# A change to a kernel

A Trainium2 kernel in raw Bass. Each change is traced through the code before it is run; then its result is given, and at the end why.

## The inputs

From the reference program:

~~~python
kernel_name = 'mk_recurrent_d1_jaxref_r8_604d7a'
~~~

The reference program's inputs, by name, type and shape:

~~~text
L0_attn_x: float32 [4, 1024, 128]
L0_attn_ln1_w: float32 [6, 128]
L0_attn_ln1_b: float32 [6, 128]
L0_attn_wq: float32 [6, 128, 128]
L0_attn_wk: float32 [6, 128, 128]
L0_attn_wv: float32 [6, 128, 128]
L0_attn_wo: float32 [6, 128, 128]
L0_attn_bo: float32 [6, 128]
L0_attn_ln2_w: float32 [6, 128]
L0_attn_ln2_b: float32 [6, 128]
L0_attn_w1: float32 [6, 128, 512]
L0_attn_w2: float32 [6, 512, 128]
L0_ffn_router_w: float32 [8, 128]
L0_ffn_router_b: float32 [8]
L0_ffn_expert_w: float32 [8, 128, 128]
L0_ffn_expert_b: float32 [8, 128]
~~~

## The kernel

This version passes the check below. Parts that the changes do not touch are left out, as marked.

~~~python
from contextlib import ExitStack
import concourse.bass as bass
from concourse import mybir
ALU = mybir.AluOpType
ACT = mybir.ActivationFunctionType
AX_X = mybir.AxisListType.X
F32 = mybir.dt.float32
F32R = mybir.dt.float32r
I32 = mybir.dt.int32
EPS = 1e-5
SLOPE = 0.01
def build_program(nc, x_in, ln_params, wq, wk, wv, wo, bo, w1, w2, router_wT, router_b, expert_wT, expert_b, out):
    NBATCH, T, D = x_in.shape
    L = wq.shape[0]
    FF = w1.shape[2]
    E = router_wT.shape[1]
    H = 8
    DH = D // H
    P = 128
    NT = T // P
    HALF = T // 2
    NC = FF // P
    NF = 2 * NC
    assert NBATCH == 4 and D == P and NT == 8 and NC == 4 and E == 8
    with ExitStack() as ctx:
        def sb(name, shape, dt=F32):
            return ctx.enter_context(nc.sbuf_tensor(name, shape, dt))
# ... lines 28 to 31 left out
        psT = ps("psT", [P, T])
        psM = ps("psM", [P, T])
# ... lines 34 to 42 stand in the diff
        wv_all = sb("wv_all", [P, L, D])
        wo_all = sb("wo_all", [P, L, D])
        w1_all = sb("w1_all", [P, L, FF])
        w2_all = sb("w2_all", [P, L, NC, D])
# ... lines 47 to 53 left out
        ident = sb("ident", [P, P])
# ... lines 55 to 64 left out
        rstd = sb("rstd", [P, 2, NT])
        shift = sb("shift", [P, 2, NT])
        xh1 = sb("xh1", [P, 2, T])
        xnT = sb("xnT", [P, T])
# ... lines 69 to 86 left out
        xn2_hi = sb("xn2_hi", [P, T], F32R)
        xn2_lo = sb("xn2_lo", [P, T], F32R)
        hsl = sb("hsl", [P, 2, HALF])
        hid = sb("hid", [P, NC, HALF])
        ewn = sb("ewn", [P, E, D])
        ew_hi = sb("ew_hi", [P, E, D], F32R)
        ew_lo = sb("ew_lo", [P, E, D], F32R)
        rwT = sb("rwT", [P, E])
        rb_bc = sb("rb_bc", [P, E])
        eb_diag = sb("eb_diag", [NT * E, NT, D])
        lg = sb("lg", [P, NT, E])
# ... lines 98 to 122 stand in the diff
                S[name] = sem(name)
            return S[name]
        def wait(eng, name, value):
            if isinstance(value, int) and value <= 0:
                return
            eng.wait_ge(sig(name), value)
        def tile(a, t):
            return a[:, t * P:(t + 1) * P]
# ... lines 131 to 134 left out
        def xb(a, b, lo=0, n=T):
            if isinstance(b, int):
                return a[:, b, lo:lo + n]
            return a[:, :, :].rearrange("p b t -> p (b t)")[:, bass.ds(b * T + lo, n)]
        def of_layer(a, l, lo, n):
# ... lines 140 to 142 left out
            if isinstance(l, int):
                return flat[:, l * w + lo:l * w + lo + n]
            return flat[:, bass.ds(l * w + lo, n)]
        def param(k, l):
# ... lines 147 to 157 stand in the diff
            with eng.Fori(1, L) as l:
# ... lines 159 to 174 left out
        def _(sp):
            sp.dma_start(xraw[:, 0, :], x_in[0].rearrange("(p t) d -> p (t d)", p=P)) \
                .then_inc(sig("x_first_loaded"), 16)
            sp.dma_start(ewn[:, :, :], expert_wT).then_inc(sig("expert_loaded"), 16)
# ... lines 179 to 184 stand in the diff
                sp.dma_start(wv_all[:, l, :], wv[l]).then_inc(sig("attn_loaded"), 16)
                sp.dma_start(wo_all[:, l, :], wo[l]).then_inc(sig("attn_loaded"), 16)
                sp.dma_start(w1_all[:, l, :], w1[l]).then_inc(sig("ffn_loaded"), 16)
                sp.dma_start(w2_all[:, l, :, :], w2[l].rearrange("(p c) d -> p c d", c=NC)) \
                    .then_inc(sig("ffn_loaded"), 16)
            for b in range(NBATCH):
                sp.wait_ge(sig("out_ready"), b + 1)
                sp.dma_start(out[b].rearrange("(p t) d -> p (t d)", p=P), xraw[:, b, :]) \
                    .then_inc(sig("stored"), 16)
            sp.wait_ge(sig("stored"), 16 * NBATCH)
        @block.tensor
        def _(pe):
            def transposes(dst, src):
                for t in range(NT):
                    last = nc.tensor.transpose(tile(dst, t), tile(src, t), ident[:, :])
                return last
            def split_product(dst, hi_w, lo_w, hi_x, lo_x):
                nc.tensor.matmul(dst, hi_w, hi_x, start=True, stop=False)
                nc.tensor.matmul(dst, lo_w, hi_x, start=False, stop=False)
                return nc.tensor.matmul(dst, hi_w, lo_x, start=False, stop=True)
# ... lines 205 to 216 stand in the diff
                pe.wait_ge(sig("pickT_ready"), b + 1)
                wait(pe, "bias_added", 2 * b + half)
                for t in range(4):
# ... lines 220 to 256 stand in the diff
                cols = slice(half * HALF, (half + 1) * HALF)
                split_product(psH[:, i % 2, :], w1_hi[:, c, :], w1_lo[:, c, :], xn2_hi[:, cols], xn2_lo[:, cols]) \
                    .then_inc(sig("h_done"), 1)
# ... lines 260 to 265 stand in the diff
                    last = nc.tensor.matmul(tile(psY, t), tile(hid[:, i % NC, :], t), of_layer(w2_all, l, c * D, D),
                                            start=(c == 0 and t == 0), stop=(c == NC - 1), skip_group_check=True)
                if c == NC - 1:
                    last.then_inc(sig("y_done"), 1)
            def slot(l, j):
# ... lines 271 to 273 left out
                def ffn_step(i):
                    if ffn:
                        if i < NF:
                            if i == 0 and j == 2:
                                pe.wait_ge(sig("w1_staged"), l + 1)
# ... lines 279 to 284 stand in the diff
                    pe.wait_ge(sig("xnT_ready"), n + 1)
                    if j == 0:
                        pe.wait_ge(sig("wkv_staged"), l + 1)
                    for h in (0, 1):
                        last = nc.tensor.matmul(psT[:, h * HALF:(h + 1) * HALF], wk_s[:, :],
                                                xnT[:, h * HALF:(h + 1) * HALF], start=True, stop=True)
                    last.then_inc(sig("k_done"), 1)
                    wait(pe, "x1_added", n)
                    for t in range(NT):
                        last = nc.tensor.matmul(tile(psM, t), tile(xnT, t), of_layer(wq_all, l, 0, D),
                                                start=True, stop=True)
                    last.then_inc(sig("q_done"), 1)
# ... lines 297 to 301 left out
                if attn:
                    pe.wait_ge(sig("expk_ready"), n + 1)
                    transposes(psT, expk).then_inc(sig("tk_done"), 1)
# ... lines 305 to 311 left out
                if attn:
# ... lines 313 to 315 left out
                    for t in range(NT):
                        last = nc.tensor.matmul(psS[:, 0:D], tile(xh1[:, j % 2, :], t), tile(expkT, t),
# ... lines 318 to 332 left out
                if norm2:
# ... lines 334 to 336 left out
                    transposes(psT, xh2).then_inc(sig("t2_done"), 1)
                if attn:
# ... lines 339 to 341 left out
                    for t in range(NT):
                        last = nc.tensor.matmul(tile(psM, t), tile(qsmT, t), mix[:, :], start=True, stop=True)
                    last.then_inc(sig("attn_done"), 1)
                ffn_step(8)
                if norm1_next(l, j):
                    pe.wait_ge(sig("xh1a_ready"), 4 * (n + 2))
                    pe.wait_ge(sig("xh1b_ready"), n + 2)
                    pe.wait_ge(sig("qsmT_ready"), n + 1)
                    wait(pe, "xn2_ready", n)
                    transposes(psT, xh1[:, (j + 1) % 2, :]).then_inc(sig("t1_done"), 1)
                ffn_step(9)
            pe.wait_ge(sig("ffn_loaded"), 16 * 2 * L)
# ... lines 354 to 362 stand in the diff
            slots(pe, slot)
        @block.scalar
        def _(act):
            act.dma_start(rwT[:, :], router_wT).then_inc(sig("router_loaded"), 16)
            act.dma_start(rb_bc[:, :], router_b.rearrange("(a e) -> a e", a=1).broadcast_to([P, E])) \
                .then_inc(sig("router_loaded"), 16)
# ... lines 369 to 412 stand in the diff
                .then_inc(sig("ew_hi_ready"), 1)
# ... lines 414 to 420 stand in the diff
                    last = nc.scalar.activation(gate[:, b, :], gate[:, b, :], ACT.Silu)
                last.then_inc(sig("gate_ready"), 1)
            def slot(l, j):
                (attn, _), (norm2, lm), (ffn, _) = items(l, j)
                n = 4 * l + j
                f = n - 2
                def slope(i):
                    if ffn:
# ... lines 429 to 439 stand in the diff
                        wait(act, "t2_done", n - 1)
                    dst = xh1[:, (j + 1) % 2, :] if norm == 0 else xh2
                    batch = (j + 1) % 4 if norm == 0 else (j - 1) % 4
                    for t in tiles:
                        nc.scalar.activation(tile(dst, t), xb(X, batch, t * P, P), ACT.Identity,
                                             bias=shift[:, norm, t:t + 1], scale=rstd[:, norm, t:t + 1]) \
                            .then_inc(sig(("xh1a_ready", "xh2_ready")[norm]), 1)
# ... lines 447 to 461 left out
                if attn:
                    act.wait_ge(sig("tk_done"), n + 1)
                    nc.scalar.activation(expkT[:, :], psT[:, :], ACT.Copy).then_inc(sig("expkT_ready"), 1)
# ... lines 465 to 474 left out
                if attn:
                    act.wait_ge(sig("tq_done"), n + 1)
                    nc.scalar.activation(qsmT[:, :], psT[:, :], ACT.Copy).then_inc(sig("qsmT_ready"), 1)
                slope(7)
                if norm2:
                    act.wait_ge(sig("t2_done"), n)
                    wait(act, "xn2_lo_ready", 2 * (n - 1))
                    if j == 1:
# ... lines 483 to 497 stand in the diff
            def tile_statistics(norm, name, src, tiles=range(NT)):
                for t in tiles:
                    last = nc.vector.bn_stats(st[:, norm, t, :], src(t))
                last.then_inc(sig(name + "_st"), 1)
            def token_statistics(norm, name, st_count, count):
                dve.wait_ge(sig(name + "_st"), st_count)
                nc.vector.tensor_tensor(negmean[:, norm, :], st[:, norm, :, 1], st[:, norm, :, 4], ALU.add)
                nc.vector.tensor_tensor(sdiff[:, norm, :], st[:, norm, :, 1], st[:, norm, :, 4], ALU.subtract)
                nc.vector.tensor_tensor(sdev[:, norm, :], st[:, norm, :, 2], st[:, norm, :, 5], ALU.add) \
                    .then_inc(sig(name + "_sum"), 1)
                dve.wait_ge(sig(name + "_sum"), count)
                nc.vector.tensor_tensor(sdiff[:, norm, :], sdiff[:, norm, :], sdiff[:, norm, :], ALU.mult)
                nc.vector.tensor_scalar(negmean[:, norm, :], negmean[:, norm, :], -0.5, None, ALU.mult)
                nc.vector.tensor_scalar(sdev[:, norm, :], sdev[:, norm, :], 1.0 / D, EPS, ALU.mult, ALU.add) \
                    .then_inc(sig(name + "_sq"), 1)
                dve.wait_ge(sig(name + "_sq"), count)
# ... lines 514 to 530 stand in the diff
                nc.vector.tensor_tensor(lg[:, :, :], psS[:, 0:NT * E].rearrange("p (t e) -> p t e", e=E),
                                        rb_bc[:, :].unsqueeze(1).broadcast_to([P, NT, E]), ALU.add) \
                    .then_inc(sig("lg_ready"), 1)
                dve.wait_ge(sig("lg_ready"), b + 1)
                nc.vector.tensor_reduce(lmax[:, :], lg[:, :, :], AX_X, ALU.max).then_inc(sig("lmax_ready"), 1)
                dve.wait_ge(sig("lmax_ready"), b + 1)
                nc.vector.tensor_tensor(eq[:, :, :], lg[:, :, :],
                                        lmax[:, :].unsqueeze(2).broadcast_to([P, NT, E]), ALU.is_equal) \
                    .then_inc(sig("eq_ready"), 1)
                nc.vector.tensor_tensor(lg[:, :, :], lg[:, :, :],
                                        lmax[:, :].unsqueeze(2).broadcast_to([P, NT, E]), ALU.subtract) \
                    .then_inc(sig("lsub_ready"), 1)
                dve.wait_ge(sig("eq_ready"), b + 1)
                nc.vector.tensor_tensor(eq[:, :, :], eq[:, :, :],
                                        rank[:, :].unsqueeze(1).broadcast_to([P, NT, E]), ALU.mult) \
                    .then_inc(sig("score_ready"), 1)
                dve.wait_ge(sig("score_ready"), b + 1)
                nc.vector.tensor_reduce(lmax2[:, :], eq[:, :, :], AX_X, ALU.max).then_inc(sig("lmax2_ready"), 1)
                dve.wait_ge(sig("lmax2_ready"), b + 1)
                nc.vector.tensor_tensor(eq[:, :, :], eq[:, :, :],
                                        lmax2[:, :].unsqueeze(2).broadcast_to([P, NT, E]), ALU.is_equal) \
                    .then_inc(sig("first_ready"), 1)
            def pick_weight(b):
                dve.wait_ge(sig("lexp_ready"), b + 1)
                nc.vector.tensor_reduce(lsum[:, :], le[:, :, :], AX_X, ALU.add).then_inc(sig("lsum_ready"), 1)
                dve.wait_ge(sig("lsum_ready"), b + 1)
# ... lines 557 to 611 stand in the diff
            input_variances(0)
            dve.wait_ge(sig("x_loaded"), 16 * (NBATCH - 1))
            input_statistics(1, 0)
# ... lines 615 to 624 left out
            dve.wait_ge(sig("rank_ready"), E)
# ... lines 626 to 646 stand in the diff
                f = n - 2
                par = j % 2
                fbatch = (j - 2) % 4
                nbatch = (j - 1) % 4
                def leaky(i):
                    if ffn:
# ... lines 653 to 658 stand in the diff
                    wait(dve, "xnT_ready", n)
# ... lines 660 to 662 left out
                    nc.vector.tensor_copy(wv_s[:, :], of_layer(wv_all, l, 0, D)).then_inc(sig("wkv_staged"), 1)
# ... lines 664 to 667 left out
                if ffn:
                    dve.wait_ge(sig("xn2_ready"), f + 1)
                    wait(dve, "h_done", NF * f)
                    nc.vector.tensor_copy(xn2_hi[:, :], xn2[:, :]).then_inc(sig("xn2_hi_ready"), 1)
# ... lines 672 to 695 left out
                if attn:
# ... lines 697 to 704 left out
                    if j == 0:
                        dve.wait_ge(sig("bias_done"), l + 1)
                        nc.vector.tensor_copy(bias_row[:, :], psS[:, 0:D]).then_inc(sig("bias_ready"), 1)
                if norm1_next(l, j):
                    wait(dve, "y_added", 2 * (n - 3) + 2)
# ... lines 710 to 717 stand in the diff
                        .then_inc(sig("qsum_ready"), 1)
                leaky(4)
                if attn:
                    dve.wait_ge(sig("qsum_ready"), n + 1)
                    nc.vector.reciprocal(qrec[:, :], qsum[:, :]).then_inc(sig("qrec_ready"), 1)
                    nc.vector.reciprocal(krec[:, :], ksum[:, par:par + 1]).then_inc(sig("krec_ready"), 1)
                    dve.wait_ge(sig("g_done"), n + 1)
# ... lines 725 to 734 left out
                if attn:
                    dve.wait_ge(sig("mix_done"), n + 1)
                    dve.wait_ge(sig("krec_ready"), n + 1)
                    nc.vector.scalar_tensor_tensor(mix[:, :], psS[:, 0:D], krec[:, 0:1], bias_row[:, :],
                                                   ALU.mult, ALU.add).then_inc(sig("mix_ready"), 1)
                if norm1_next(l, j):
                    normalise_rest(n + 1, (j + 1) % 4, (j + 1) % 2)
                leaky(7)
# ... lines 743 to 748 stand in the diff
                        nc.vector.tensor_copy(w1_hi[:, :, :],
# ... lines 750 to 752 left out
            dve.wait_ge(sig("attn_loaded"), 16 * 4 * L)
# ... lines 754 to 762 stand in the diff
            for b in range(NBATCH):
                if b == NBATCH - 1:
# ... lines 765 to 768 left out
        def _(pool):
# ... lines 770 to 781 stand in the diff
                .then_inc(sig("mask_step"), 1)
# ... lines 783 to 786 left out
            for e in range(E):
                nc.gpsimd.memset(rank[:, e:e + 1], float(E - e)).then_inc(sig("rank_ready"), 1)
            def reciprocal_deviations(norm, name, count):
                pool.wait_ge(sig(name + "_var"), count)
                nc.gpsimd.tensor_tensor(rstd[:, norm, :], veps[:, norm, :], minus_half[:, :], ALU.pow) \
                    .then_inc(sig(name + "_rstd"), 1)
# ... lines 793 to 820 stand in the diff
                        cols = slice(h * HALF, (h + 1) * HALF)
                        nc.gpsimd.tensor_tensor(xn2_lo[:, cols], xn2[:, cols], xn2_hi[:, cols].bitcast(F32),
                                                ALU.subtract).then_inc(sig("xn2_lo_ready"), 1)
# ... lines 824 to 847 stand in the diff
                nc.gpsimd.tensor_tensor(xraw[:, b, :], xraw[:, b, :], gate[:, b, :], ALU.add) \
# ... lines 849 to 877 left out
~~~

## The check

Each version is built for the chip and then run in the instruction-level simulator with its race detector on. The run must end, and the outputs must be finite and agree with the reference within bounds. A version can fail by a data race, a semaphore race, a deadlock, NaN or inf, wrong values, a read of memory that it has not written, or a refusal by the build. The simulator fills memory that was never written with NaN and refuses most reads of bytes that still belong to an earlier tile.

## Change 1, to the kernel above

~~~diff
--- before.py
+++ after.py
@@ -34,9 +34,8 @@
         psY = ps("psY", [P, HALF])
         psS = ps("psS", [P, HALF])
         psH = ps("psH", [P, 2, HALF])
-        tokens = sb("tokens", [P, 2 * NBATCH, T])
-        xraw = tokens[:, 0:NBATCH, :]
-        X = tokens[:, NBATCH:, :]
+        xraw = sb("xraw", [P, NBATCH, T])
+        X = sb("X", [P, NBATCH, T])
         gate = sb("gate", [P, NBATCH, T])
         wq_all = sb("wq_all", [P, L, D])
         wk_all = sb("wk_all", [P, L, D])
@@ -98,25 +97,29 @@
         lmax = sb("lmax", [P, NT])
         eq = sb("eq", [P, NT, E])
         lmax2 = sb("lmax2", [P, NT])
-        pick = sb("pick", [P, NT, E])
+        pick = sb("pick", [P, 2, NT, E])
         le = sb("le", [P, NT, E])
         lsum = sb("lsum", [P, NT])
         lrec = sb("lrec", [P, NT])
         pickT = sb("pickT", [NT * E, P])
         NBUF = 4
         ebuf = sb("ebuf", [P, NBUF, E, D])
-        ACT_PRODUCT = (0, 1, 2, 3, 4, 5, 6, 7)
         DVE_SUM = (3, 7)
-        def act_products(t):
-            return sum(u < t for u in ACT_PRODUCT)
-        def dve_products(t):
-            return 2 * t - act_products(t)
-        def dve_sums(t):
-            return sum(u < t for u in DVE_SUM)
-        def pool_sums(t):
-            return t - dve_sums(t)
-        def through(upto, b, t):
-            return upto(NT) * b + upto(t + 1) if t >= 0 else upto(NT) * (b - 1) + upto(NT + t + 1)
+        def expert_tokens(b):
+            return xnT[:, :] if b < NBATCH - 1 else hid[:, 0:2, :].rearrange("p c t -> p (c t)")
+        def expert_bank(b, t, half):
+            if b < 2 and t % 2 == 0:
+                return psM[:, half * HALF:(half + 1) * HALF]
+            return psH[:, half, :]
+        def dve_sums(b, t):
+            return len(DVE_SUM) * b + sum(u <= t for u in DVE_SUM)
+        def pool_sums(b, t):
+            return NT * b + t + 1 - dve_sums(b, t)
+        def summed_before(b, t):
+            b, t = (b, t - NBUF) if t >= NBUF else (b - 1, t - NBUF + NT)
+            return dve_sums(b, t) if t in DVE_SUM else pool_sums(b, t)
+        def in_slot(b):
+            return 0 if b < NBATCH - 1 else 1
         S = {}
         def sig(name):
             if name not in S:
@@ -147,11 +150,6 @@
             if isinstance(l, int):
                 return lnp[:, k, l:l + 1]
             return lnp[:, k, bass.ds(l, 1)]
-        def batches(eng, body):
-            body(0, True)
-            with eng.Fori(1, NBATCH - 1) as b:
-                body(b, True)
-            body(NBATCH - 1, False)
         def slots(eng, slot):
             for j in range(4):
                 slot(0, j)
@@ -179,6 +177,9 @@
             for b in range(1, NBATCH):
                 sp.dma_start(xraw[:, b, :], x_in[b].rearrange("(p t) d -> p (t d)", p=P)) \
                     .then_inc(sig("x_loaded"), 16)
+            sp.wait_ge(sig("eb_zeroed"), 1)
+            for t in range(NT):
+                sp.dma_start(eb_diag[E * t:E * (t + 1), t, :], expert_b).then_inc(sig("eb_loaded"), 16)
             for l in range(L):
                 sp.dma_start(wk_all[:, l, :], wk[l]).then_inc(sig("attn_loaded"), 16)
                 sp.dma_start(wq_all[:, l, :], wq[l]).then_inc(sig("attn_loaded"), 16)
@@ -205,12 +206,14 @@
             def normalised_tiles(b):
                 pe.wait_ge(sig("const_ready"), 5)
                 pe.wait_ge(sig("xh0_ready"), b + 1)
-                transposes(psT, xh1[:, 0, :]).then_inc(sig("t0_done"), 1)
+                wait(pe, "xn0T_ready", b)
+                transposes(psT, xh1[:, in_slot(b), :]).then_inc(sig("t0_done"), 1)
             def logits(b):
                 pe.wait_ge(sig("router_loaded"), 32)
                 pe.wait_ge(sig("xn0T_ready"), b + 1)
+                wait(pe, "lg_ready", b)
                 for t in range(NT):
-                    last = nc.tensor.matmul(psS[:, t * E:(t + 1) * E], tile(xnT, t), rwT[:, :],
+                    last = nc.tensor.matmul(psS[:, t * E:(t + 1) * E], tile(expert_tokens(b), t), rwT[:, :],
                                             start=True, stop=True)
                 last.then_inc(sig("logits_done"), 1)
             def picked_bias(b, half):
@@ -220,37 +223,40 @@
                     last = nc.tensor.matmul(tile(psY, t), pickT[:, :], eb_diag[:, 4 * half + t, :],
                                             start=True, stop=True)
                 last.then_inc(sig("ebias_done"), 1)
-            def expert_batch(b, more):
-                for t in range(NT):
-                    if t % 4 == 0:
-                        pe.wait_ge(sig("xn0_lo_ready"), 2 * b + t // 4 + 1)
-                    bank = (psM[:, :], psH[:, :, :].rearrange("p a b -> p (a b)"))[t % 2]
-                    wait(pe, "picked_dve", through(dve_products, b, t - 2))
-                    wait(pe, "picked_act", through(act_products, b, t - 2))
-                    for h in range(2):
-                        split_product(bank[:, h * HALF:(h + 1) * HALF], tile(xn2_hi, t), tile(xn2_lo, t),
-                                      ew_hi[:, 4 * h:4 * h + 4, :], ew_lo[:, 4 * h:4 * h + 4, :]) \
-                            .then_inc(sig("experts_done"), 1)
-                    if t in (1, 3) and not (isinstance(b, int) and b == 0):
-                        picked_bias(b - 1, t // 2)
-                    if t == 3 and more:
-                        normalised_tiles(b + 1)
-                    if t == 5 and more:
-                        logits(b + 1)
-                    if t == 5:
-                        pe.wait_ge(sig("const_ready"), 5)
-                        wait(pe, "bias_added", 2 * b)
-                        nc.tensor.transpose(psY[0:NT * E, 0:P], pick[:, :, :].rearrange("p t e -> p (t e)"),
-                                            ident[:, :]).then_inc(sig("pickT_done"), 1)
+            def expert_step(b, t):
+                if t % 4 == 0:
+                    pe.wait_ge(sig("xn0_lo_ready"), 2 * b + t // 4 + 1)
+                before = t - 1 if b >= 2 else t - 2
+                for h, picked in enumerate(("picked_dve", "picked_act")):
+                    wait(pe, picked, NT * b + before + 1)
+                    split_product(expert_bank(b, t, h), tile(xn2_hi, t), tile(xn2_lo, t),
+                                  ew_hi[:, 4 * h:4 * h + 4, :], ew_lo[:, 4 * h:4 * h + 4, :]) \
+                        .then_inc(sig("experts_done"), 1)
+                if t in (1, 3) and b > 0:
+                    picked_bias(b - 1, t // 2)
+                if t == 5:
+                    pe.wait_ge(sig("const_ready"), 5)
+                    wait(pe, "bias_added", 2 * b)
+                    nc.tensor.transpose(psY[0:NT * E, 0:P], pick[:, b % 2, :, :].rearrange("p t e -> p (t e)"),
+                                        ident[:, :]).then_inc(sig("pickT_done"), 1)
             normalised_tiles(0)
             logits(0)
             pe.wait_ge(sig("ew_split"), 1)
             pe.wait_ge(sig("eb_loaded"), 16 * NT)
-            batches(pe, expert_batch)
-            for half in range(2):
-                picked_bias(NBATCH - 1, half)
+            for b in range(2):
+                for t in range(NT):
+                    expert_step(b, t)
+                    if t == 3:
+                        normalised_tiles(b + 1)
+                    if t == 5:
+                        logits(b + 1)
+                    if t == 6 and b == 1:
+                        normalised_tiles(3)
+            logits(3)
             def w1_step(f, i):
                 half, c = i // NC, i % NC
+                if isinstance(f, int) and f == 0 and i < 2:
+                    pe.wait_ge(sig(("picked_dve", "picked_act")[i]), NT * NBATCH)
                 if c == 0:
                     pe.wait_ge(sig("xn2_lo_ready"), 2 * f + half + 1)
                 wait(pe, "hid_ready", NF * f + i - 1)
@@ -260,6 +266,8 @@
             def w2_step(f, l, i):
                 c = i % NC
                 pe.wait_ge(sig("hid_ready"), NF * f + i + 1)
+                if isinstance(f, int) and f == 0 and i == 0:
+                    pe.wait_ge(sig("bias_added"), 2 * NBATCH)
                 if c == 0:
                     wait(pe, "y_added", 2 * f + i // NC)
                 for t in range(4):
@@ -279,6 +287,10 @@
                             w1_step(f, i)
                         if i >= 2:
                             w2_step(f, lf, i - 2)
+                    elif attn and i < NT:
+                        expert_step(n + 2, i)
+                    elif attn and n == 1:
+                        picked_bias(NBATCH - 1, i - NT)
                 ffn_step(0)
                 ffn_step(1)
                 if attn:
@@ -354,9 +366,8 @@
             pe.wait_ge(sig("attn_loaded"), 16 * 4 * L)
             pe.wait_ge(sig("param_loaded"), 16 * 2)
             pe.wait_ge(sig("ones_ready"), 1)
-            pe.wait_ge(sig("picked_dve"), NBATCH * dve_products(NT))
-            pe.wait_ge(sig("picked_act"), NBATCH * act_products(NT))
-            pe.wait_ge(sig("bias_added"), 2 * NBATCH)
+            pe.wait_ge(sig("lg_ready"), NBATCH)
+            pe.wait_ge(sig("xn0T_ready"), NBATCH)
             pe.wait_ge(sig("xh1a_ready"), 4)
             pe.wait_ge(sig("xh1b_ready"), 1)
             transposes(psT, xh1[:, 0, :]).then_inc(sig("t1_done"), 1)
@@ -369,44 +380,38 @@
             act.dma_start(lnp[:, :, :], ln_params).then_inc(sig("param_loaded"), 16)
             act.dma_start(bo_row[:, :, :], bo.rearrange("l (a d) -> a l d", a=1)).then_inc(sig("param_loaded"), 16)
             def normalise_input(b, tiles):
+                k = in_slot(b)
                 if tiles.start == 0:
-                    act.wait_ge(sig("ln1_shift"), b + 1)
-                    wait(act, "t0_done", b)
-                    wait(act, "x0_ready", b)
+                    act.wait_ge(sig("in_shift"), b + 1)
+                    if k == 0:
+                        wait(act, "t0_done", b)
+                        wait(act, "x0_ready", b)
                 for t in tiles:
-                    last = nc.scalar.activation(tile(xh1[:, 0, :], t), xb(xraw, b, t * P, P), ACT.Identity,
-                                                bias=shift[:, 0, t:t + 1], scale=rstd[:, 0, t:t + 1])
+                    last = nc.scalar.activation(tile(xh1[:, k, :], t), xb(xraw, b, t * P, P), ACT.Identity,
+                                                bias=shift[:, k, t:t + 1], scale=rstd[:, k, t:t + 1])
                 if tiles.stop == NT:
                     last.then_inc(sig("xh0_ready"), 1)
             def residual_stream(b):
                 act.wait_ge(sig("xh0_ready"), b + 1)
-                nc.scalar.activation(xb(X, b), xh1[:, 0, :], ACT.Copy).then_inc(sig("x0_ready"), 1)
+                nc.scalar.activation(xb(X, b), xh1[:, in_slot(b), :], ACT.Copy).then_inc(sig("x0_ready"), 1)
             def feature_major(b):
                 act.wait_ge(sig("t0_done"), b + 1)
-                wait(act, "xn0_lo_ready", 2 * b)
-                nc.scalar.activation(xnT[:, :], psT[:, :], ACT.Copy).then_inc(sig("xn0T_ready"), 1)
+                if b < NBATCH - 1:
+                    wait(act, "xn0_lo_ready", 2 * b)
+                nc.scalar.activation(expert_tokens(b), psT[:, :], ACT.Copy).then_inc(sig("xn0T_ready"), 1)
             def router_exponentials(b):
                 act.wait_ge(sig("lsub_ready"), b + 1)
                 nc.scalar.activation(le[:, :, :], lg[:, :, :], ACT.Exp).then_inc(sig("lexp_ready"), 1)
-            def expert_batch(b, more):
-                for t in range(NT):
-                    if t in ACT_PRODUCT:
-                        act.wait_ge(sig("experts_done"), 2 * NT * b + 2 * t + 2)
-                        act.wait_ge(sig("pick_ready"), b + 1)
-                        wait(act, "dve_summed", through(dve_sums, b, t - NBUF))
-                        wait(act, "pool_summed", through(pool_sums, b, t - NBUF))
-                        bank = (psM[:, HALF:], psH[:, 1, :])[t % 2]
-                        for e in range(4):
-                            last = nc.scalar.activation(ebuf[:, t % NBUF, 4 + e, :], tile(bank, e), ACT.Copy,
-                                                        scale=pick[:, t, 4 + e:5 + e])
-                        last.then_inc(sig("picked_act"), 1)
-                    if more and t < 3:
-                        normalise_input(b + 1, range(3 * t, min(3 * t + 3, NT)))
-                    if more and t == 4:
-                        feature_major(b + 1)
-                        residual_stream(b + 1)
-                    if more and t == 6:
-                        router_exponentials(b + 1)
+            def expert_step(b, t):
+                act.wait_ge(sig("experts_done"), 2 * NT * b + 2 * t + 2)
+                act.wait_ge(sig("pick_ready"), b + 1)
+                if NT * b + t >= NBUF:
+                    act.wait_ge(sig("dve_summed" if (t - NBUF) % NT in DVE_SUM else "pool_summed"),
+                                summed_before(b, t))
+                for e in range(4):
+                    last = nc.scalar.activation(ebuf[:, t % NBUF, 4 + e, :], tile(expert_bank(b, t, 1), e), ACT.Copy,
+                                                scale=pick[:, b % 2, t, 4 + e:5 + e])
+                last.then_inc(sig("picked_act"), 1)
             normalise_input(0, range(NT))
             act.wait_ge(sig("expert_loaded"), 16)
             nc.scalar.activation(ew_hi[:, :, :], ewn[:, :, :], ACT.Copy) \
@@ -414,7 +419,29 @@
             feature_major(0)
             residual_stream(0)
             router_exponentials(0)
-            batches(act, expert_batch)
+            for b in range(2):
+                for t in range(NT):
+                    expert_step(b, t)
+                    if t < 3:
+                        normalise_input(b + 1, range(3 * t, min(3 * t + 3, NT)))
+                    if t == 4:
+                        feature_major(b + 1)
+                        residual_stream(b + 1)
+                    if t == 5 and b == 1:
+                        normalise_input(3, range(NT))
+                    if t == 6:
+                        router_exponentials(b + 1)
+                    if t == 7 and b == 1:
+                        feature_major(3)
+                        residual_stream(3)
+            act.wait_ge(sig("t0_done"), 3)
+            act.wait_ge(sig("x0_ready"), 3)
+            act.wait_ge(sig("ln1_shift"), 1)
+            for t in range(4):
+                nc.scalar.activation(tile(xh1[:, 0, :], t), xb(X, 0, t * P, P), ACT.Identity,
+                                     bias=shift[:, 0, t:t + 1], scale=rstd[:, 0, t:t + 1]) \
+                    .then_inc(sig("xh1a_ready"), 1)
+            router_exponentials(3)
             def gates():
                 act.wait_ge(sig("bias_added"), 2 * NBATCH)
                 for b in range(NBATCH):
@@ -429,11 +456,13 @@
                         act.wait_ge(sig("h_done"), NF * f + i + 1)
                         nc.scalar.activation(hsl[:, i % 2, :], psH[:, i % 2, :], ACT.Copy, scale=SLOPE) \
                             .then_inc(sig("hsl_ready"), 1)
+                    elif attn:
+                        expert_step(n + 2, i)
                 def normalise(norm, tiles):
                     if not (norm2, norm1_next(l, j))[norm == 0]:
                         return
                     if tiles.start == 0 and norm == 0:
-                        act.wait_ge(sig("ln1_shift"), NBATCH + n + 2)
+                        act.wait_ge(sig("ln1_shift"), n + 2)
                         wait(act, "g_done", n)
                     elif tiles.start == 0:
                         wait(act, "ln2_shift", n)
@@ -483,15 +512,8 @@
                         act.wait_ge(sig("ln2_staged"), l + 1)
                     nc.scalar.activation(xn2[:, :], psT[:, :], ACT.Identity, bias=lns[:, 3:4], scale=lns[:, 2:3]) \
                         .then_inc(sig("xn2_ready"), 1)
-                if isinstance(n, int) and n == 0:
+                if isinstance(n, int) and n == 2:
                     gates()
-            act.wait_ge(sig("t0_done"), NBATCH)
-            act.wait_ge(sig("x0_ready"), NBATCH)
-            act.wait_ge(sig("ln1_shift"), NBATCH + 1)
-            for t in range(4):
-                nc.scalar.activation(tile(xh1[:, 0, :], t), xb(X, 0, t * P, P), ACT.Identity,
-                                     bias=shift[:, 0, t:t + 1], scale=rstd[:, 0, t:t + 1]) \
-                    .then_inc(sig("xh1a_ready"), 1)
             slots(act, slot)
         @block.vector
         def _(dve):
@@ -514,17 +536,19 @@
                 nc.vector.scalar_tensor_tensor(veps[:, norm, :], sdiff[:, norm, :], 0.25, sdev[:, norm, :],
                                                ALU.mult, ALU.add).then_inc(sig(name + "_var"), 1)
             def input_statistics(b, half):
-                tile_statistics(0, "ln1", lambda t: xb(tokens, b, t * P, P), range(4 * half, 4 * half + 4))
+                tile_statistics(in_slot(b), "in", lambda t: xb(xraw, b, t * P, P), range(4 * half, 4 * half + 4))
             def input_variances(b):
-                wait(dve, "ln1_shift", b)
-                token_statistics(0, "ln1", 2 * b + 2, b + 1)
+                if in_slot(b) == 0:
+                    wait(dve, "in_shift", b)
+                token_statistics(in_slot(b), "in", 2 * b + 2, b + 1)
             def split_input(b, half):
                 cols = slice(half * HALF, (half + 1) * HALF)
+                src = expert_tokens(b)
                 wait(dve, "experts_done", 2 * NT * (b - 1) + NT * (half + 1))
                 dve.wait_ge(sig("xn0T_ready"), b + 1)
-                nc.vector.tensor_copy(xn2_hi[:, cols], xnT[:, cols]).then_inc(sig("xn0_hi_ready"), 1)
+                nc.vector.tensor_copy(xn2_hi[:, cols], src[:, cols]).then_inc(sig("xn0_hi_ready"), 1)
                 dve.wait_ge(sig("xn0_hi_ready"), 2 * b + half + 1)
-                nc.vector.tensor_tensor(xn2_lo[:, cols], xnT[:, cols], xn2_hi[:, cols].bitcast(F32),
+                nc.vector.tensor_tensor(xn2_lo[:, cols], src[:, cols], xn2_hi[:, cols].bitcast(F32),
                                         ALU.subtract).then_inc(sig("xn0_lo_ready"), 1)
             def route(b):
                 dve.wait_ge(sig("logits_done"), b + 1)
@@ -557,55 +581,52 @@
                 nc.vector.reciprocal(lrec[:, :], lsum[:, :]).then_inc(sig("lrec_ready"), 1)
                 dve.wait_ge(sig("first_ready"), b + 1)
                 dve.wait_ge(sig("lrec_ready"), b + 1)
-                wait(dve, "pickT_done", b)
-                wait(dve, "picked_act", act_products(NT) * b)
-                nc.vector.tensor_tensor(pick[:, :, :], eq[:, :, :],
+                wait(dve, "pickT_done", b - 1)
+                wait(dve, "picked_act", NT * (b - 1))
+                nc.vector.tensor_tensor(pick[:, b % 2, :, :], eq[:, :, :],
                                         lrec[:, :].unsqueeze(2).broadcast_to([P, NT, E]), ALU.mult) \
                     .then_inc(sig("pick_ready"), 1)
                 dve.wait_ge(sig("pick_ready"), b + 1)
             def add_bias(b, half):
                 dve.wait_ge(sig("ebias_done"), 2 * b + half + 1)
-                wait(dve, "pool_summed", through(pool_sums, b, 4 * half + 3))
-                wait(dve, "dve_summed", through(dve_sums, b, 4 * half + 3))
+                dve.wait_ge(sig("pool_summed"), pool_sums(b, 4 * half + 3))
+                dve.wait_ge(sig("dve_summed"), dve_sums(b, 4 * half + 3))
                 nc.vector.tensor_tensor(xb(gate, b, half * HALF, HALF), xb(gate, b, half * HALF, HALF), psY[:, :],
                                         ALU.add).then_inc(sig("bias_added"), 1)
-            def expert_batch(b, more):
-                for t in range(NT):
-                    for h in range(2):
-                        if h == 1 and t in ACT_PRODUCT:
-                            continue
-                        dve.wait_ge(sig("experts_done"), 2 * NT * b + 2 * t + h + 1)
-                        wait(dve, "dve_summed", through(dve_sums, b, t - NBUF))
-                        wait(dve, "pool_summed", through(pool_sums, b, t - NBUF))
-                        bank = (psM[:, h * HALF:(h + 1) * HALF], psH[:, h, :])[t % 2]
-                        nc.vector.tensor_tensor(
-                            ebuf[:, t % NBUF, 4 * h:4 * h + 4, :],
-                            bank.rearrange("p (e d) -> p e d", d=D),
-                            pick[:, t, 4 * h:4 * h + 4].unsqueeze(2).broadcast_to([P, 4, D]), ALU.mult) \
-                            .then_inc(sig("picked_dve"), 1)
-                    if t in DVE_SUM:
-                        wait(dve, "picked_dve", through(dve_products, b, t))
-                        wait(dve, "picked_act", through(act_products, b, t))
-                        nc.vector.tensor_reduce(xb(gate, b, t * P, P),
-                                                ebuf[:, t % NBUF, :, :].rearrange("p e d -> p d e"), AX_X, ALU.add) \
-                            .then_inc(sig("dve_summed"), 1)
-                    if t in (2, 4) and not (isinstance(b, int) and b == 0):
-                        add_bias(b - 1, t // 2 - 1)
-                    if t == 0:
-                        split_input(b, 1)
-                    if t in (2, 3) and more:
-                        input_statistics(b + 2, t - 2)
-                    if t == 4 and more:
-                        input_variances(b + 2)
-                    if t == 5 and more:
-                        split_input(b + 1, 0)
-                    if t == 6:
-                        dve.wait_ge(sig("pickT_done"), b + 1)
-                        nc.vector.tensor_copy(pickT[:, :], psY[0:NT * E, 0:P]).then_inc(sig("pickT_ready"), 1)
-                        if more:
-                            route(b + 1)
-                if more:
-                    pick_weight(b + 1)
+            def expert_step(b, t):
+                dve.wait_ge(sig("experts_done"), 2 * NT * b + 2 * t + 1)
+                if NT * b + t >= NBUF:
+                    dve.wait_ge(sig("dve_summed" if (t - NBUF) % NT in DVE_SUM else "pool_summed"),
+                                summed_before(b, t))
+                nc.vector.tensor_tensor(
+                    ebuf[:, t % NBUF, 0:4, :],
+                    expert_bank(b, t, 0).rearrange("p (e d) -> p e d", d=D),
+                    pick[:, b % 2, t, 0:4].unsqueeze(2).broadcast_to([P, 4, D]), ALU.mult) \
+                    .then_inc(sig("picked_dve"), 1)
+                if t in DVE_SUM:
+                    dve.wait_ge(sig("picked_dve"), NT * b + t + 1)
+                    dve.wait_ge(sig("picked_act"), NT * b + t + 1)
+                    nc.vector.tensor_reduce(xb(gate, b, t * P, P),
+                                            ebuf[:, t % NBUF, :, :].rearrange("p e d -> p d e"), AX_X, ALU.add) \
+                        .then_inc(sig("dve_summed"), 1)
+                if t in (2, 4) and b > 0:
+                    add_bias(b - 1, t // 2 - 1)
+                if t == 0:
+                    split_input(b, 1)
+                if t == 5 and b < NBATCH - 1:
+                    split_input(b + 1, 0)
+                if t == 6:
+                    dve.wait_ge(sig("pickT_done"), b + 1)
+                    nc.vector.tensor_copy(pickT[:, :], psY[0:NT * E, 0:P]).then_inc(sig("pickT_ready"), 1)
+            def normalise_rest(item, batch, par):
+                dve.wait_ge(sig("ln1_shift"), item + 1)
+                wait(dve, "g_done", item - 1)
+                for t in range(4, 8):
+                    last = nc.vector.tensor_scalar(tile(xh1[:, par, :], t), xb(X, batch, t * P, P),
+                                                   rstd[:, 0, t:t + 1], shift[:, 0, t:t + 1], ALU.mult, ALU.add)
+                last.then_inc(sig("xh1b_ready"), 1)
+            def norm1_half(batch, half):
+                tile_statistics(0, "ln1", lambda t: xb(X, batch, t * P, P), range(4 * half, 4 * half + 4))
             dve.wait_ge(sig("x_first_loaded"), 16)
             input_statistics(0, 0)
             input_statistics(0, 1)
@@ -626,21 +647,32 @@
             dve.wait_ge(sig("router_loaded"), 32)
             route(0)
             pick_weight(0)
-            dve.wait_ge(sig("x0_ready"), 1)
-            batches(dve, expert_batch)
+            for b in range(2):
+                for t in range(NT):
+                    expert_step(b, t)
+                    if b == 0 and t in (2, 3):
+                        input_statistics(2, t - 2)
+                    if b == 0 and t == 4:
+                        input_variances(2)
+                    if b == 1 and t == 1:
+                        input_statistics(3, 0)
+                        input_statistics(3, 1)
+                        input_variances(3)
+                    if b == 1 and t == 4:
+                        dve.wait_ge(sig("in_shift"), 3)
+                        norm1_half(0, 0)
+                        norm1_half(0, 1)
+                        token_statistics(0, "ln1", 2, 1)
+                    if t == 6:
+                        route(b + 1)
+                pick_weight(b + 1)
+            normalise_rest(0, 0, 0)
+            route(3)
+            pick_weight(3)
             def add_y(f, batch, half):
                 dve.wait_ge(sig("y_done"), 2 * f + half + 1)
                 nc.vector.tensor_tensor(xb(X, batch, half * HALF, HALF), xb(X, batch, half * HALF, HALF), psY[:, :],
                                         ALU.add).then_inc(sig("y_added"), 1)
-            def normalise_rest(item, batch, par):
-                dve.wait_ge(sig("ln1_shift"), NBATCH + item + 1)
-                wait(dve, "g_done", item - 1)
-                for t in range(4, 8):
-                    last = nc.vector.tensor_scalar(tile(xh1[:, par, :], t), xb(X, batch, t * P, P),
-                                                   rstd[:, 0, t:t + 1], shift[:, 0, t:t + 1], ALU.mult, ALU.add)
-                last.then_inc(sig("xh1b_ready"), 1)
-            def norm1_half(batch, half):
-                tile_statistics(0, "ln1", lambda t: xb(X, batch, t * P, P), range(4 * half, 4 * half + 4))
             def slot(l, j):
                 (attn, _), (norm2, _), (ffn, lf) = items(l, j)
                 n = 4 * l + j
@@ -653,6 +685,8 @@
                         dve.wait_ge(sig("hsl_ready"), NF * f + i + 1)
                         nc.vector.tensor_tensor(hid[:, i % NC, :], psH[:, i % 2, :], hsl[:, i % 2, :], ALU.max) \
                             .then_inc(sig("hid_ready"), 1)
+                    elif attn:
+                        expert_step(n + 2, i)
                 if attn and j == 0:
                     wait(dve, "k_done", n)
                     wait(dve, "ctx_done", n)
@@ -710,8 +744,8 @@
                     norm1_half((j + 1) % 4, 1)
                 leaky(3)
                 if norm1_next(l, j):
-                    dve.wait_ge(sig("ln1_shift"), NBATCH + n + 1)
-                    token_statistics(0, "ln1", 2 * NBATCH + 2 * n + 4, NBATCH + n + 2)
+                    dve.wait_ge(sig("ln1_shift"), n + 1)
+                    token_statistics(0, "ln1", 2 * n + 4, n + 2)
                 if attn:
                     dve.wait_ge(sig("expq_ready"), n + 1)
                     nc.vector.tensor_reduce(qsum[:, :], by_head(qe[:, :]), AX_X, ALU.add) \
@@ -743,6 +777,9 @@
                 if not isinstance(n, int) or n + 2 < 4 * L:
                     wait(dve, "y_added", 2 * (n - 2) + 1)
                     norm1_half((j + 2) % 4, 0)
+                if isinstance(n, int) and n == 1:
+                    for half in range(2):
+                        add_bias(NBATCH - 1, half)
                 if j == 1:
                     if attn:
                         wait(dve, "h_done", NF * (4 * l))
@@ -754,9 +791,6 @@
             dve.wait_ge(sig("ffn_loaded"), 16 * 2 * L)
             dve.wait_ge(sig("x0_ready"), NBATCH)
             norm1_half(1, 0)
-            normalise_rest(0, 0, 0)
-            for half in range(2):
-                add_bias(NBATCH - 1, half)
             slots(dve, slot)
             add_y(4 * L - 1, 3, 1)
             dve.wait_ge(sig("gate_ready"), 1)
@@ -770,12 +804,10 @@
             nc.gpsimd.memset(ident[:, :], 0.0).then_inc(sig("const_ready"), 1)
             nc.gpsimd.memset(head_mask[:, :], 1.0).then_inc(sig("const_ready"), 1)
             nc.gpsimd.memset(minus_half[:, :], -0.5).then_inc(sig("const_ready"), 1)
-            nc.gpsimd.memset(eb_diag[:, :, :], 0.0).then_inc(sig("const_ready"), 1)
-            pool.wait_ge(sig("const_ready"), 4)
+            nc.gpsimd.memset(eb_diag[:, :, :], 0.0).then_inc(sig("eb_zeroed"), 1)
+            pool.wait_ge(sig("const_ready"), 3)
             nc.gpsimd.affine_select(out=ident[:, :], in_=ident[:, :], compare_op=ALU.not_equal, fill=1.0, base=0,
                                     pattern=[[-1, P]], channel_multiplier=1).then_inc(sig("const_ready"), 1)
-            for t in range(NT):
-                pool.dma_start(eb_diag[E * t:E * (t + 1), t, :], expert_b).then_inc(sig("eb_loaded"), 16)
             by = head_mask[:, :].rearrange("p (g d) -> p g d", d=DH)
             nc.gpsimd.affine_select(out=by, in_=by, compare_op=ALU.is_ge, fill=0.0, base=0,
                                     pattern=[[-DH, H], [0, DH]], channel_multiplier=1) \
@@ -793,28 +825,26 @@
                 pool.wait_ge(sig(name + "_rstd"), count)
                 nc.gpsimd.tensor_tensor(shift[:, norm, :], negmean[:, norm, :], rstd[:, norm, :], ALU.mult) \
                     .then_inc(sig(name + "_shift"), 1)
-            def expert_batch(b, more):
-                for t in range(NT):
-                    if t in DVE_SUM:
-                        continue
-                    wait(pool, "picked_dve", through(dve_products, b, t))
-                    wait(pool, "picked_act", through(act_products, b, t))
-                    a = ebuf[:, t % NBUF, :, :]
-                    nc.gpsimd.tensor_tensor(a[:, 0:4, :], a[:, 0:4, :], a[:, 4:8, :], ALU.add) \
-                        .then_inc(sig("sum4"), 1)
-                    wait(pool, "sum4", through(pool_sums, b, t))
-                    nc.gpsimd.tensor_tensor(a[:, 0:2, :], a[:, 0:2, :], a[:, 2:4, :], ALU.add) \
-                        .then_inc(sig("sum2"), 1)
-                    wait(pool, "sum2", through(pool_sums, b, t))
-                    nc.gpsimd.tensor_tensor(xb(gate, b, t * P, P), a[:, 0, :], a[:, 1, :], ALU.add) \
-                        .then_inc(sig("pool_summed"), 1)
-                    if more and t == 4:
-                        pool.wait_ge(sig("xh0_ready"), b + 2)
-                        reciprocal_deviations(0, "ln1", b + 3)
+            def expert_sum(b, t):
+                pool.wait_ge(sig("picked_dve"), NT * b + t + 1)
+                pool.wait_ge(sig("picked_act"), NT * b + t + 1)
+                a = ebuf[:, t % NBUF, :, :]
+                nc.gpsimd.tensor_tensor(a[:, 0:4, :], a[:, 0:4, :], a[:, 4:8, :], ALU.add) \
+                    .then_inc(sig("sum4"), 1)
+                pool.wait_ge(sig("sum4"), pool_sums(b, t))
+                nc.gpsimd.tensor_tensor(a[:, 0:2, :], a[:, 0:2, :], a[:, 2:4, :], ALU.add) \
+                    .then_inc(sig("sum2"), 1)
+                pool.wait_ge(sig("sum2"), pool_sums(b, t))
+                nc.gpsimd.tensor_tensor(xb(gate, b, t * P, P), a[:, 0, :], a[:, 1, :], ALU.add) \
+                    .then_inc(sig("pool_summed"), 1)
             def slot(l, j):
                 (attn, _), (norm2, _), (ffn, _) = items(l, j)
                 n = 4 * l + j
                 f = n - 2
+                def sums(*tiles):
+                    if attn and not ffn:
+                        for t in tiles:
+                            expert_sum(n + 2, t)
                 if ffn:
                     pool.wait_ge(sig("xn2_hi_ready"), f + 1)
                     for h in range(2):
@@ -824,24 +854,38 @@
                 if norm2:
                     wait(pool, "xh2_ready", NT * (n - 1))
                     reciprocal_deviations(1, "ln2", n)
+                sums(0, 1, 2)
                 if norm1_next(l, j):
                     pool.wait_ge(sig("xh1a_ready"), 4 * (n + 1))
                     pool.wait_ge(sig("xh1b_ready"), n + 1)
-                    reciprocal_deviations(0, "ln1", NBATCH + n + 2)
+                    reciprocal_deviations(0, "ln1", n + 2)
+                sums(4)
                 if attn:
                     pool.wait_ge(sig("qrec_ready"), n + 1)
                     wait(pool, "tq_done", n)
                     nc.gpsimd.tensor_tensor(by_head(qsm[:, :]), by_head(qe[:, :]), over_head(qrec[:, :]), ALU.mult) \
                         .then_inc(sig("qsm_ready"), 1)
+                sums(5, 6)
                 if attn and j == 1:
                     pool.wait_ge(sig("w1_hi_ready"), l + 1)
                     nc.gpsimd.tensor_tensor(w1_lo[:, :, :],
                                             of_layer(w1_all, l, 0, FF).rearrange("p (m c) -> p c m", c=NC),
                                             w1_hi[:, :, :].bitcast(F32), ALU.subtract).then_inc(sig("w1_staged"), 1)
-            reciprocal_deviations(0, "ln1", 1)
+            reciprocal_deviations(0, "in", 1)
             pool.wait_ge(sig("xh0_ready"), 1)
-            reciprocal_deviations(0, "ln1", 2)
-            batches(pool, expert_batch)
+            reciprocal_deviations(0, "in", 2)
+            for b in range(2):
+                for t in range(NT):
+                    if t not in DVE_SUM:
+                        expert_sum(b, t)
+                    if b == 0 and t == 4:
+                        pool.wait_ge(sig("xh0_ready"), 2)
+                        reciprocal_deviations(0, "in", 3)
+                    if b == 1 and t == 1:
+                        reciprocal_deviations(1, "in", 4)
+                    if b == 1 and t == 4:
+                        pool.wait_ge(sig("xh0_ready"), 3)
+                        reciprocal_deviations(0, "ln1", 1)
             slots(pool, slot)
             for b in range(NBATCH):
                 pool.wait_ge(sig("gated"), b + 1)
~~~

### Trace

1. Hunks in order.
- `tokens` splits into `xraw` and `X`.
- `pick` gains a 2-deep axis; the counting helpers become `dve_sums`, `pool_sums`, `summed_before`; `expert_tokens(3)` aliases `hid[:, 0:2]`; `expert_bank` keeps only psH for batches 2 and 3.
- `batches` goes; the eb_diag DMAs move to SP behind `eb_zeroed`.
- PE: experts 0 and 1 stay in front, experts 2 and 3 move into slots n=0 and n=1 through `ffn_step`; waits are added in `w1_step` and `w2_step`.
- ACT and DVE: the same move through `slope` and `leaky`; input statistics use the names "in_*" and rows 0/1; ln1 counts drop NBATCH.
- Pool: `sums(...)` inside the slots; `const_ready` loses the eb_diag increment.

2. Sums and ebuf. `pool_sums(0,4)` = 5-1 = 4, and Pool has then summed 0, 1, 2, 4. `pool_sums(3,7)` = 32-8 = 24 = 4·6. `summed_before(2,3)` gives (1,7), which is in DVE_SUM, value 4; `summed_before(2,0)` gives (1,4), value 10. Both name the last user of that ebuf slot. Pool's slot calls cover tiles 0, 1, 2, 4, 5, 6. These counts agree.

3. Expert banks. For b=1, t=0 (psM), `before` = -2, so the wait is 7, which covers b=0, t=6. For b=2, t=0, `before` = -1, so the wait is 16 on each half: every earlier pick, psM included, is over before slot 0's q matmuls write psM. For f=0, `w1_step` waits for 32 picks per half of psH. No bank is taken too early.

4. psY and pickT. The b=3 transpose at t=5 waits `bias_added` 6, which DVE gives at steps 2 and 4 of b=3. `picked_bias(3,0)` at `ffn_step(8)` waits `pickT_ready` 4, given in `leaky(6)`. `picked_bias(3,1)` waits `bias_added` 7; DVE's add_bias(3,0) comes after `leaky(7)` and needs `ebias_done` 7, which PE gave at step 8. The t1 transposes in between need `xh1b_ready`, issued on DVE before `leaky(7)`. No cycle. `w2_step` at f=0 waits for 8.

5. Preamble. PE's `logits(3)` needs `xn0T_ready` 4, from ACT at b=1, t=7, which needs t0 number 4 (PE, b=1, t=6), which needs `normalise_input(3)` (ACT, t=5), which needs `in_shift` 4 from Pool after tile 1. DVE issues `input_variances(3)` at t=1. The chain runs forward. The removed `x0_ready` 1 wait ahead of DVE's reads of X[0] is covered: `pick_weight(0)` waits `lexp_ready`, an ACT instruction issued after `residual_stream(0)`, and the Trainium skill's ScalarE queue is strict FIFO.

6. `const_ready`. Printed increments are now three memsets and one affine_select, which makes 4, while PE still waits for 5. Does PE hang? The second head_mask select, after "mask_step", is in the left-out lines 783-786. If it increments `const_ready`, as four lines holding a wait and a select suggest, the total is 5 and PE proceeds. If not, PE stops at its first wait. The deciding line is left out, so this stays open.

7. `pick`. `pick_weight(3)` writes half 1 and waits `picked_act` 16 and `pickT_done` 2, both reached before the slots. DVE's own reads are covered by its `picked_dve` 16 wait in `expert_step(1, 7)`. In order.

8. xnT, batch 2. `expert_tokens(2)` is xnT. `split_input(2, 0)` runs at b=1, t=5. `split_input(2, 1)` runs in `expert_step(2, 0)`, now `leaky(0)` of slot 0. It reads xnT columns 512-1023 on DVE. Slot 0 also makes its own xnT: PE waits `xnT_ready` n+1 = 1 before the k matmuls. What keeps that write behind the read?

9. The write's source, t1 of item 0, is issued before the slots, after `lg_ready` 4, `xn0T_ready` 4, `xh1a_ready` 4 and `xh1b_ready` 1. DVE gives `lg_ready` 4 in `route(3)`, before it reaches slot 0. None of the four counts follows `split_input(2, 1)`. The wait that would order them is `xn0_lo_ready` 6, and no printed instruction on the t1 path has it; PE asks for 6 only at `expert_step(2, 4)`.

10. Could expert traffic supply the order? PE runs only steps 0 and 1 ahead of the `xnT_ready` wait. Step 1 waits `picked_dve` 17, the DVE product of t=0, issued before `split_input(2, 1)`. Step 2 waits 18, the first count issued after the split, but step 2 cannot precede `xnT_ready` without a hang. So ACT passing `slope(0)` and `slope(1)` learns nothing of the split.

11. Which engine writes xnT in a slot? The line is left out. All printed readers of psT in the slots (expkT, qsmT, xn2) are ACT, and DVE's staging block waits `xnT_ready` n as for another engine's reader. ACT is the likely writer. The staging printed for DVE stands ahead of anything after `if ffn:`, so a staging wait on ACT would not cover `leaky(0)` either. A DVE writer placed after `leaky(0)`, behind a wait or an explicit drain that covers the split's reads, would close the question.

12. The old arrangement did not need such a wait: every split came before the last experts, and ACT's last products followed them. Batch 3 is safe now: `hid` is rewritten first at slot 2, by DVE behind `hsl_ready` 1, which follows PE's wait for `picked_dve` 32 in `w1_step`, given after `split_input(3, 1)` in slot 1.

13. Remaining: tiles 0-3 of xh1[:, 1] are rewritten by ACT in slot 0 after its own `t0_done` 4 wait. Row 1 of rstd/shift is rewritten in slot 1, behind `xh1a_ready` from slot 0. Growth of `pick` is 256 bytes per partition.

14. Weighing. The strongest finding is the unordered pair on xnT: DVE's second-half split of batch 2 in slot 0 against slot 0's overwrite after t1. The `const_ready` count would stop the run earlier, but probably closes in a left-out line. Both rest partly on unseen code, so a pass keeps real weight. The forecast is a data race on xnT.

Verdict before the run: it fails with a data race (chance of passing: 40 in 100).

### Result

The version deadlocked.

~~~text
DeadlockException: Deadlock detected!
simulate(): machine quiescent with 10 timeline(s) still parked — deadlock:
  The program has branches, so an instruction said to be still to come may never run.
  Core 0: PE is stuck at I-114 (EventSemaphore, just before kernel.py:200): const_ready (Sem109) is 4 and must be >= 5. Everything found on this core that adds to it has run; PL I-4086 (TensorScalarAffineSelect, kernel.py:809) is the last in program order.
  Core 0: SP is stuck at I-103 (DMACopy, kernel.py:193): out_ready (Sem107) is 0 and must be >= 1. PL I-4475 (TensorTensor, kernel.py:892) would add 1, but comes 203 instructions after I-4110, where PL is stuck; 3 more instructions would add to it.
  Core 0: ACT is stuck at I-1995 (Activation, kernel.py:401): t0_done (Sem111) is 0 and must be >= 1. PE I-122 (Matmult, kernel.py:200) would add 1, but comes 8 instructions after I-114, where PE is stuck; 3 more instructions would add to it.
  Core 0: PL is stuck at I-4110 (EventSemaphore, just before kernel.py:832): picked_dve (Sem118) is 0 and must be >= 1. DVE I-2831 (TensorTensor, kernel.py:601) would add 1, but comes 16 instructions after I-2802, where DVE is stuck; 31 mor
~~~

## Trying a fix

Step 6 names the fault and leaves it open. The message closes it: `const_ready` is 4, PE needs 5, and I-4086 at line 809, the `ident` select, is its last increment. The eb_diag memset now increments `eb_zeroed`; both PE waits, including the one in `expert_step`, must ask for 4.

~~~diff
--- before.py
+++ after.py
@@ -205,5 +205,5 @@
                 return nc.tensor.matmul(dst, hi_w, lo_x, start=False, stop=True)
             def normalised_tiles(b):
-                pe.wait_ge(sig("const_ready"), 5)
+                pe.wait_ge(sig("const_ready"), 4)
                 pe.wait_ge(sig("xh0_ready"), b + 1)
                 wait(pe, "xn0T_ready", b)
@@ -236,5 +236,5 @@
                     picked_bias(b - 1, t // 2)
                 if t == 5:
-                    pe.wait_ge(sig("const_ready"), 5)
+                    pe.wait_ge(sig("const_ready"), 4)
                     wait(pe, "bias_added", 2 * b)
                     nc.tensor.transpose(psY[0:NT * E, 0:P], pick[:, b % 2, :, :].rearrange("p t e -> p (t e)"),
~~~

Three memsets and the `ident` select make 4, and the select runs after Pool's wait for 3, so `ident` is complete when PE proceeds. eb_diag stays ordered through `eb_zeroed` and `eb_loaded`. The patch adds no wait. The risk is a fault hidden by the early stop: `split_input(2, 1)` in slot 0 reads xnT on DVE, and no printed wait holds slot 0's rewrite behind it. That weighs nearly as much as a pass. Chance of passing: 42 in 100.

The patched version failed with a data race.

~~~text
RaceCondition: Single-core race (core 0)
WRITE(xnT) without proper synchronization with prior op READ(xnT) which is DVE instruction #166, but this WRITE is only synchronized with DVE instructions through #164.
Prior Instruction I-3062 : DVE TensorCopy wait:S[xn0T_ready]>=3 out=[dt.float32r@xn2_hi_set+512:[[1024, 128], [1, 512]]] in=[dt.float32@xnT_set+512:[[1024, 128], [1, 512]]]  update:S[xn0_hi_ready]++1
Current Instruction I-2168 : ACT Activation wait:S[wkv_staged]>=1 out=[dt.float32@xnT_set:[[1024, 128], [1, 1024]]] in=[dt.float32@psT_set:[[1024, 128], [1, 1024]], dt.float32@lns_set+1:[[4, 128], [1, 1]], dt.float32@lns_set:[[4, 128], [1, 1]], 0] func=ActivationFunctionType.Identity  update:S[xnT_ready]++1
~~~

### A second try, on top of the first

The first fault is gone: PE passes `const_ready` 4, and a race that the early stop hid now shows. It is the pair of steps 8 and 9. I-3062 is the `tensor_copy` of `split_input(2, 1)`, reading xnT from column 512; I-2168 is ACT's write of the whole xnT in slot 0, reading psT. ACT's wait for `wkv_staged` 1 orders it behind DVE #164, while the read is #166. Moving batch 2 into the slots put that split behind the staging. The subtract after the copy reads xnT too, and gives `xn0_lo_ready` 2·2+1+1 = 6. ACT must hold that count before it writes. `feature_major` has the like wait for batches 1 and 2. PE cannot take it before t1: the split follows PE's slot 0 step. Batch 3 splits `hid`, so no second xnT wait is needed.

~~~diff
--- before.py
+++ after.py
@@ -515,4 +515,5 @@
                 if isinstance(n, int) and n == 2:
                     gates()
+            act.wait_ge(sig("xn0_lo_ready"), 6)
             slots(act, slot)
         @block.vector
~~~

Every xnT write of the slots now follows both reads. DVE needs only `experts_done` 33, `pool_summed` 10 and `xn0T_ready` 3 to give 6; PE's slot 0 step asks for 16 picks per half, which ACT gave before this wait. So no cycle shows in printed lines, unless a left-out DVE wait before `leaky(0)` needs ACT. Counts 7 and 8 follow 6 on DVE. A further race in the later slots remains possible, yet a pass is likelier. Chance of passing: 76 in 100.

The patched version passed the check.

The run confirms that `const_ready` 4 and ACT's wait for `xn0_lo_ready` 6 suffice together. The first alone ended in the race on xnT; the second was not tried alone, and no version was run on a chip. The wait cures the race, but it also holds ACT's `expert_step(2, 0)`. "DVE needs only" three counts is false: before slot 0 it also waits for `lexp_ready` 4 and `x0_ready` 4, which ACT gives earlier. Of the 16 picks per half, ACT gave only those of `picked_act`; DVE gave those of `picked_dve`, before the slots.

## Why change 1 failed

A wait above the total of its increments never passes: this comes from the code's arithmetic and the first message. Before the change, four memsets plus the select on ident made exactly 5. A chip would hang too: the Trainium skill's page on debugging hangs names unsatisfiable semaphore waits as a cause.

The second fault's rule: a write over a buffer must be ordered after every earlier read of it on another engine, by waits that cover the last such read on each such engine, directly or through a chain of waits. A count from earlier in the reader's stream does not cover a read issued later.

The trace in hindsight. Step 6 had the right question and the right printed count, but left the answer open and leaned the wrong way: "If it increments `const_ready`, as four lines holding a wait and a select suggest, the total is 5". Nothing supported that increment. The diff speaks against it: the printed increments had already made the full count that PE waited for, and the edit removed one while also lowering Pool's wait from 4 to 3. Step 14 then ranked this below the race.

Step 5 called the preamble chain forward, though its first PE wait could not pass. It also rested the dropped `x0_ready` wait on ACT queue order. The better closing is by semaphores: `normalise_input(1)` waits `x0_ready` 1, Pool waits `xh0_ready` 2, and DVE waits `in_shift` 3 before reading X[0].

The xnT race of steps 8 to 11 was real. The second run reported it once the hang was gone, with ACT as the writer that step 11 called likely and a staging wait that falls short as that step said. The patched version orders the pair and passes. The forecast named a true fault, but not the one that stopped the first run.

To carry over. When a change moves one increment of a shared counting semaphore to a new name, recount the remaining increments against every wait on the old name, on all engines; a neighbouring wait that the same edit lowered is a sign that the others may need lowering too. A hang can hide a race, so when a change moves a read later, also check which wait holds the buffer's next write behind it.
